# A change to a kernel

A Trainium2 kernel in raw Bass. Each change is traced through the code before it is run; then its result is given, and at the end why.

## The inputs

From the reference program:

~~~python
kernel_name = 'mk_decoder_preln_d2_seqx_r8_99a5a8'
~~~

The reference program's inputs, by name, type and shape:

~~~text
x: float32 [4, 256, 256]
ctx_2048: float32 [4, 256, 256]
itok_BxS_13_99985: int32 [4, 256]
L0_attn_Wqkv: float32 [256, 768]
L0_attn_Wo: float32 [256, 256]
L0_ffn_Wg: float32 [16, 256]
L0_ffn_W1: float32 [16, 176, 256]
L0_ffn_W3: float32 [16, 176, 256]
L0_ffn_W2: float32 [16, 256, 176]
L0_ffn_Ws1: float32 [352, 256]
L0_ffn_Ws3: float32 [352, 256]
L0_ffn_Ws2: float32 [256, 352]
L1_attn_w_qkv: float32 [768, 256]
L1_attn_w_proj: float32 [256, 256]
L1_ffn_w_gate: float32 [1024, 256]
L1_ffn_w_up: float32 [1024, 256]
L1_ffn_w_down: float32 [256, 1024]
L1_ffn_ln_weight: float32 [1024]
~~~

## The kernel

This version passes the check below. Parts that the changes do not touch are left out, as marked.

~~~python
from contextlib import ExitStack
import numpy as np
import concourse.bass as bass
from concourse import mybir
ALU = mybir.AluOpType
ACT = mybir.ActivationFunctionType
AX = mybir.AxisListType
F32 = mybir.dt.float32
F16 = mybir.dt.float16
BF16 = mybir.dt.bfloat16
I32 = mybir.dt.int32
U32 = mybir.dt.uint32
RADD = bass.bass_isa.ReduceOp.add
RMAX = bass.bass_isa.ReduceOp.max
P = 128
B, S, D = 4, 256, 256
T = B * S
KT = D // P
JT = S // P
H, HD = 16, 16
# ... lines 21 to 34 left out
ROUND = 12582912.0
# ... lines 36 to 40 left out
ITS = 2 * B
# ... lines 42 to 81 left out
def turn_bank(it):
    return 0 if it == ITS - 1 else 7
# ... lines 84 to 122 left out
        self.sem, self.per = sem, per
    def at(self, turn, k):
        return turn * self.per + k
def decoder(nc, x, tok, w0, wg, ctxT, w1, w3, w2, tern, lnw, const, ident16, sel0, out):
    ctx = ExitStack()
    with ctx:
        cursor = [-(-nc.sbuf_base // 32) * 32]
        def sb(name, shape, dt, at=None):
            size = int(np.prod(shape[1:])) * {F32: 4, F16: 2, BF16: 2, I32: 4}[dt]
            if at is None:
                at = cursor[0]
                cursor[0] += -(-size // 32) * 32
            t = nc.alloc_sbuf_tensor_at(name, shape, dt, offset=at)
            assert at + size <= nc.sbuf_usable_end, (name, at + size)
            return t
        def sig(name, per=1):
            return Signal(ctx.enter_context(nc.semaphore(name)), per)
        xs = sb("xs", [P, 2 * B, D], F32)
# ... lines 141 to 146 left out
        half = sb("half", [P, 11], F32)
# ... lines 148 to 169 left out
        sels = sb("sels", [P, MOE_PAD], F16)
        yah = sb("yah", [P, 3, KT, S], F16)
        yal = sb("yal", [P, 3, KT, S], F16)
        qTs, kTs = zip(*[(sb(f"qT{n}", [P, H // 2, S], F16), sb(f"kT{n}", [P, H // 2, S], F16)) for n in range(2)])
        pk0 = sb("pk0", [P, 2, 2, 512], F32)
        pk1e = sb("pk1e", [P, 2, 512], F32)
        qst = sb("qst", [P, JT, H, 64], F16)
        kst = sb("kst", [P, JT, H, 64], F16)
        vts = [sb(f"vt{n}", [P, JT, H, 32], F32) for n in range(2)]
        st = sb("st", [P, 2, JT, 6], F32)
# ... lines 180 to 185 stand in the diff
        yTl = sb("yTl", [P, KT, S], F16)
        ra_at = cursor[0]
        rA = sb("rA", [P, 512], F32)
        rB = sb("rB", [P, 512], F32)
        rr_at = cursor[0]
        rr = sb("rr", [P, JT, 512], F32)
        pk1o = sb("pk1o", [P, 2, 512], F32)
        pk1 = (pk1e, pk1o)
        nmx = sb("nmx", [P, JT, H], F32)
        mtok = sb("mtok", [P, JT, 2, 64], BF16)
# ... lines 196 to 243 left out
        cs, cq, ce, cm = [sb(name, [P, B, KT, D], F32, at=w_at + n * 2 * W_COLS + free_at)
                          for n, name in enumerate(("cs", "cq", "ce", "cm"))]
# ... lines 246 to 263 left out
        ps = ctx.enter_context(nc.psum_tensor("ps", [P, 8, 512], F32))
# ... lines 265 to 286 left out
        k_const = sig("k_const")
        w0_hi = sig("w0_hi")
        w0_lo = sig("w0_lo")
        c_amax = sig("c_amax")
        c_all = sig("c_all")
        c_done = sig("c_done")
        c_hi = sig("c_hi")
        c_lo = sig("c_lo")
        t_ok = sig("t_ok")
        stats = sig("stats")
        moments = sig("moments")
# ... lines 298 to 303 stand in the diff
        fT = sig("fT")
        f_hi = sig("f_hi")
        f_lo = sig("f_lo")
        qkv_ok = sig("qkv_ok", 2)
        rope_ok = sig("rope_ok", 2)
        qk_hi = sig("qk_hi", 2)
        v_ok = sig("v_ok", 2)
        qk_st = sig("qk_st", 2)
        st_T = sig("st_T", 4)
        st_a = sig("st_a", 2)
        st_d = sig("st_d", 2)
# ... lines 315 to 329 left out
        q_ok = sig("q_ok")
# ... lines 331 to 371 left out
        fr_T = sig("fr_T")
        fr_ev = sig("fr_ev")
        block = ctx.enter_context(nc.Block())
        x_v = x.rearrange("b (j p) d -> p b j d", p=P)
        out_v = out.rearrange("b (j p) d -> p b j d", p=P)
        xb = xs[:, :, :].rearrange("p (b j) d -> p b j d", b=B)
        order = [("head", 0), ("head", 1)]
        for it in range(ITS):
            order += [("router", it - 1)] * (1 <= it <= B)
            order += [("ffn", 0), ("ffn", 1)] * (it == ITS - 1)
# ... lines 382 to 387 stand in the diff
            order += [("output", it) if it < B else ("tail", it - B)]
        f_turn = {key: n for n, key in enumerate(order)}
        order = []
        for it in range(ITS):
            order += [("head", it + 1)] * (B <= it + 1 < ITS) + [("context", it) if it < B else ("output", it - B)]
        q_turn = {key: n for n, key in enumerate(order)}
        order = []
        for it in range(ITS - 1):
            order += [("head", it + 1)] * (it + 1 >= B) + [("output", it - B)] * (it >= B)
        order += [("ffn", 0), ("ffn", 1), ("output", B - 1), ("ffn", 2), ("ffn", 3)]
        r_turn = {key: n for n, key in enumerate(order)}
# ... lines 399 to 421 left out
            sp.dma_start(cd[:, :, :, :], ctxT).then_inc(d_cd.sem, 16)
            sp.dma_start(lnwb[:, :], lnw[None, :].to_broadcast([P, INNER])).then_inc(d_lnw.sem, 16)
            with sp.Fori(0, B) as b:
                sp.wait_ge(f_add.sem, 2 * b + 2)
                sp.dma_start(out_v[:, bass.ds(b, 1)], xb[:, bass.ds(b, 1)]).then_inc(d_out.sem, 16)
            sp.wait_ge(d_out.sem, 16 * B)
        @block.gpsimd
        def _(g):
            def rsqrt_ln(kind, b):
                ln = ln_turn[kind, b]
# ... lines 432 to 438 stand in the diff
                g.wait_ge(wst_hi.sem, q + 1)
                _, high, low = slice_of(q)
                for a in range(0, W_SLICE, LOW_PIECE):
                    cols = slice(a, a + LOW_PIECE)
                    last = g.tensor_tensor(low[:, cols], stage[:, q % STAGES, cols], high[:, cols], ALU.subtract)
                last.then_inc(wst_lo.sem, 1)
            def limited(it, n):
                for par in range(2):
                    g.wait_ge(p_ok.sem, p_ok.at(it, 2 * n + par + 1))
                    part = pk1[n // 3][:, par, :].rearrange("p (h q) -> p h q", q=P) if n % 3 == 0 else \
# ... lines 449 to 456 left out
            def ternary(n):
# ... lines 458 to 460 left out
                if n == 0:
                    g.tensor_scalar(wms[:, 0:1], wsc[:, 0:1], 1.0 / (QKV * D), 1e-5, ALU.mult, ALU.max)
                    stepped(g.tensor_scalar(wms[:, 1:2], aall[:, 2:3], 1.0 / (D * D), 1e-5, ALU.mult, ALU.max))
                else:
                    stepped(g.tensor_scalar(wms[:, n + 1:n + 2], wsc[:, 0:1], 1.0 / (INNER * D), 1e-5, ALU.mult, ALU.max))
                ks = slice(0, 2) if n == 0 else slice(n + 1, n + 2)
                g.tensor_tensor(winv[:, ks], wms[:, ks], half[:, 2:2 + ks.stop - ks.start], ALU.pow).then_inc(t_scale.sem, 1)
# ... lines 468 to 470 left out
                for a, z, k in parts:
                    last = g.tensor_scalar(w[:, a:z], w[:, a:z], winv[:, k:k + 1], ROUND, ALU.mult, ALU.add)
# ... lines 473 to 477 left out
                g.tensor_scalar(wt0[:, :] if n == 0 else wt[:, n - 1, :], w, -ROUND, 1.0, ALU.add, ALU.mult).then_inc(tern_q.sem, 1)
            def products(t, c):
# ... lines 480 to 485 left out
                g.tensor_tensor(fw[:, j, c * 512:(c + 1) * 512], fh[:, j, c * 512:(c + 1) * 512],
                                lnwb[:, c * 512:(c + 1) * 512], ALU.mult).then_inc(f_w.sem, 1)
            def inverse_root(t):
                j = t % 2
                g.wait_ge(f_sq.sem, t + 1)
                stepped(g.tensor_tensor(sse[:, j:j + 1], ssq[:, j:j + 1], half[:, 10:11], ALU.add))
                g.tensor_tensor(rms[:, j:j + 1], sse[:, j:j + 1], half[:, 0:1], ALU.pow).then_inc(f_p.sem, 1)
# ... lines 493 to 502 left out
            def cleared():
                g.memset(half[:, 0:2], -0.5)
                g.memset(half[:, 2:8], -1.0)
                g.memset(half[:, 8:10], LN_EPS)
                g.memset(half[:, 10:11], RMS_EPS)
# ... lines 508 to 526 left out
            rsqrt_ln("head", 0)
            context_maximum()
            context_split()
            rsqrt_ln("head", 1)
            for q in range(6):
                split_lo(q)
            rsqrt_ln("context", 0)
            rsqrt_ln("head", 2)
            split_lo(6)
            rsqrt_ln("router", 0)
# ... lines 537 to 540 left out
            rsqrt_ln("context", 1)
            rsqrt_ln("head", 3)
            rsqrt_ln("router", 1)
# ... lines 544 to 552 left out
            rsqrt_ln("context", 2)
            limited(3, 0)
            rsqrt_ln("head", 4)
            rsqrt_ln("router", 2)
# ... lines 557 to 563 left out
            rsqrt_ln("context", 3)
            limited(4, 0)
            rsqrt_ln("head", 5)
            rsqrt_ln("router", 3)
# ... lines 568 to 575 left out
            rsqrt_ln("tail", 0)
            limited(5, 0)
            rsqrt_ln("head", 6)
# ... lines 579 to 586 left out
            rsqrt_ln("tail", 1)
            limited(6, 0)
            rsqrt_ln("head", 7)
# ... lines 590 to 597 left out
            rsqrt_ln("tail", 2)
# ... lines 599 to 602 left out
            rsqrt_ln("tail", 3)
# ... lines 604 to 628 left out
        def _(pe):
            def turn32(src, ready, value, bank=7):
                pe.wait_ge(ready, value)
                for kt in range(KT):
                    for j in range(JT):
                        mm = pe.transpose(ps[:, bank, kt * S + j * P:kt * S + (j + 1) * P],
                                          src[:, j, kt * P:(kt + 1) * P], ident)
                mm.then_inc(fT.sem, 1)
            def awake(bank, count):
                for _ in range(count):
                    pe.matmul(ps[:, bank, :], idb[:, :], selh[:, 0:4, :], start=True, stop=True, skip_group_check=True)
            def awake_first(bank, count):
                pe.wait_ge(k_pool.sem, 1)
                for _ in range(count):
                    pe.matmul(ps[:, bank, 0:2 * P], ctk[:, 0, :], ctk[:, :, :], start=True, stop=True, skip_group_check=True)
            def turn16(src, ready, value, bank=7):
                pe.wait_ge(ready.sem, value)
                for kt in range(KT):
                    for j in range(JT):
                        mm = pe.transpose(bank16(bank)[:, kt * S + j * P:kt * S + (j + 1) * P],
                                          src[:, j, kt * P:(kt + 1) * P], id16[:, :])
                mm.then_inc(q_T.sem, 1)
            def three(out_ap, lh, ll, rh, rl):
                terms = [(lh, rh), (lh, rl), (ll, rh)]
                for n, (a, c) in enumerate(terms):
# ... lines 654 to 677 left out
            def scores_max(it, n):
# ... lines 679 to 692 left out
                elif n >= 3:
                    pe.wait_ge(mx_ok.sem, mx_ok.at(it, 2 * (n - 3) + 2))
                elif n < 2 and it:
                    pe.wait_ge(p_ok.sem, p_ok.at(it - 1, 10 + 2 * n))
                elif n == 2 and it:
# ... lines 698 to 701 left out
                for par in range(2):
                    bank = ps[:, first + par, :].rearrange("p (h k) -> p h k", k=width)
                    pe.matmul(bank[:, :, width - P:width], idb[:, :], mask_qk[:, 0:len(tiles), :],
                              start=True, stop=False, skip_group_check=True)
                for i, h in enumerate(tiles):
# ... lines 707 to 726 left out
            def scores_exp(it, n):
# ... lines 728 to 733 left out
                elif it == ITS - 1 and n == 1:
                    pe.wait_ge(f_lo.sem, f_turn["tail", B - 2] + 1)
# ... lines 736 to 738 left out
                for par in range(2):
                    if is_limited(it):
                        break
                    bank = ps[:, first + par, :].rearrange("p (h q) -> p h q", q=width)
                    pe.matmul(bank[:, :, 0:P], idb[:, :], mask_kq[:, 0:len(tiles), :],
                              start=True, stop=False, skip_group_check=True)
                for i, h in enumerate(tiles):
                    for part in range(2):
                        for par in range(2):
                            r = 64 * par
                            dst = ps[:, first + par, i * width:(i + 1) * width]
                            if part == 0:
                                pe.matmul(dst, selh[r:r + 48, h + par, :], mT[r:r + 48, q0:S],
                                          start=(is_limited(it) and i == 0), stop=False, skip_group_check=True)
                            else:
                                mm = pe.matmul(dst, kT[r:r + 48, h // 2, kt * P:(kt + 1) * P],
# ... lines 755 to 780 left out
            def back(it, h):
# ... lines 782 to 784 left out
                elif not is_mixed(it) and it:
                    pe.wait_ge(lg_d.sem, it)
                for grp in range(2):
                    for j in range(JT):
                        mm = pe.transpose(ps[:, back_bank(it), grp * S + j * P:grp * S + (j + 1) * P],
                                          oTs[:, grp, j * P:(j + 1) * P], ident)
                mm.then_inc(oo_ps.sem, 1)
            def first_turn(it):
                if it == ITS:
                    return
                if 1 < it <= B + 1:
                    pe.wait_ge(x_ok.sem, 2 * (it - 1))
                elif it > B + 1:
                    pe.wait_ge(f_lo.sem, f_turn["tail", it - B - 2] + 1)
# ... lines 799 to 805 stand in the diff
                    turn16(qh, hq_ok, it - B + 1)
            def project(it, j):
                if it == ITS:
                    return
                if j == 0:
                    pe.wait_ge(f_lo.sem if it < B else q_ev.sem, (f_turn if it < B else q_turn)["head", it] + 1)
                    if it == 0:
                        pe.wait_ge(w0_lo.sem, 1)
                    if it == B:
                        pe.wait_ge(tern_q.sem, 1)
                else:
# ... lines 817 to 820 left out
                for bank, a, z in ((6, 0, 512), (7, 512, QKV)):
                    if it < B:
                        mm = three(ps[:, bank, 0:z - a], lh, ll, lambda kt: W(w0h, kt, a, z), lambda kt: W(w0l, kt, a, z))
                    else:
                        for kt in range(KT):
                            mm = pe.matmul(ps[:, bank, 0:z - a], lh(kt), wt0[:, kt * QKV + a:kt * QKV + z],
                                           start=(kt == 0), stop=(kt == 1))
                mm.then_inc(qkv_ok.sem, 1)
            def router_turned(it):
                pe.wait_ge(ctk_ok.sem, it)
                if not is_mixed(it):
                    pe.wait_ge(mx_ok.sem, mx_ok.at(it + 1, 12))
                for j in range(JT):
# ... lines 834 to 840 stand in the diff
                for j in range(JT):
                    rows = slice(j * P, (j + 1) * P)
                    mm = three(ps[:, back_bank(b + 1), j * E0:(j + 1) * E0],
                               lambda kt: yah[:, s, kt, rows], lambda kt: yal[:, s, kt, rows],
                               lambda kt: WG(w0h, kt), lambda kt: WG(w0l, kt))
                mm.then_inc(lg_ok.sem, 1)
            def gate(n):
                kind, b, p = pair_of(n)
                turn = n - ALL_MOE
                if n == 0:
# ... lines 851 to 855 left out
                elif turn < 2:
                    pe.wait_ge(e_hc.sem, ALL_MOE)
                elif turn == 2:
# ... lines 859 to 863 left out
                if p == 0:
                    pe.wait_ge(f_lo.sem, f_turn["router" if kind == "moe" else "tail", b] + 1)
# ... lines 866 to 872 left out
            def first_product(n, which, bank, ready):
                kind, b, p = pair_of(n)
                s = slot_of(kind, b)
                for par in range(tiles_of(n)):
                    for m, (a, c) in enumerate(((0, 0), (0, 1), (1, 0))):
                        for kt in range(KT):
                            w = (wh, wl)[a][which][:, kt * MOE_PAD + (2 * p + par) * P:kt * MOE_PAD + (2 * p + par + 1) * P] \
                                if kind == "moe" else (ch, cl)[a][:, p, kt, par * P:(par + 1) * P]
                            mm = pe.matmul(ps[:, bank, par * S:(par + 1) * S], w, (yah, yal)[c][:, s, kt, :],
# ... lines 882 to 893 left out
            def down(n):
                kind, b, p = pair_of(n)
                last = tiles_of(n) - 1
                if kind == "moe":
# ... lines 898 to 900 left out
                    bank, first, final = 1, p == 0, n + 1 == pairs_upto(kind, b)
                    terms = [(hh[:, n % 2], w2h), (hh[:, n % 2], w2l), (hl[:, n % 2], w2h)]
                else:
# ... lines 904 to 906 left out
                    bank, first, final = gate_bank(n), True, True
                    terms = [(hs[:, n % 3], None)]
                for par in range(last + 1):
                    for j in range(JT):
                        for m, (inner, w) in enumerate(terms):
                            w = cd[:, p, par, :] if w is None else w[:, (2 * p + par) * D:(2 * p + par + 1) * D]
                            mm = pe.matmul(ps[:, bank, j * D:(j + 1) * D],
# ... lines 914 to 933 left out
            def gate_up(t, c):
# ... lines 935 to 944 left out
                elif t == FFN_WIDE:
# ... lines 946 to 954 left out
            def rounded_turned(b):
                bank = rounded_bank(b)
# ... lines 957 to 960 left out
                for kt in range(KT):
                    for j in range(JT):
                        mm = pe.transpose(bank16(bank)[:, kt * S + j * P:kt * S + (j + 1) * P],
# ... lines 964 to 977 left out
            def ffn_down(t):
                if t:
                    pe.wait_ge(f_add.sem, t)
                if t == 2:
                    pe.wait_ge(f_lo.sem, f_turn["tail", B - 1] + 1)
# ... lines 983 to 987 left out
            def output_turned(it):
                turn32(o, o_ok.sem, o_ok.at(it, 2))
            def first_output(it):
                pe.wait_ge(f_lo.sem, f_turn["output", it] + 1)
# ... lines 992 to 997 left out
            def context_turned(it):
                turn16(qq, q_ok, it + 1)
            def context_products(it):
                if it == 0:
                    pe.wait_ge(c_done.sem, 1)
                pe.wait_ge(q_ev.sem, q_turn["context", it] + 1)
                for j in range(JT):
                    for kt in range(KT):
                        mm = pe.matmul(ps[:, 6 + j, kt * D:(kt + 1) * D], yTh[:, kt, j * P:(j + 1) * P],
                                       c8[:, it, kt, :], start=True, stop=True)
                mm.then_inc(xa_ok.sem, 1)
            def rounded_output_turned(it):
                turn16(qq, q_ok, it + 1, turn_bank(it))
            def ternary_output(it):
                pe.wait_ge(q_ev.sem, q_turn["output", it - B] + 1)
                for j in range(JT):
                    for kt in range(KT):
                        mm = pe.matmul(ps[:, out_bank(it), j * D:(j + 1) * D], yTh[:, kt, j * P:(j + 1) * P],
# ... lines 1016 to 1022 stand in the diff
                down_left(it - 1)
                gates(it, 0)
                if it == 1:
                    awake(1, 5)
                if it + 1 < B:
                    first_turn(it + 1)
                ups(it, 0)
                scores_exp(it, 1)
                outs(it, 0)
                if it + 1 < B:
# ... lines 1033 to 1249 left out
        def _(act):
            first_cols = KT * QKV
            def first_weights_high(part):
                cols = (slice(0, first_cols), slice(first_cols, 2080))[part]
                act.wait_ge((d_wqkv, d_w0)[part].sem, (16, 32)[part])
                act.activation(w0h[:, cols], w0s[:, cols], ACT.Copy).then_inc(w0_hi.sem, 1)
            def masks_made():
                act.wait_ge(d_c.sem, 16)
                act.activation(idb[:, :], ident, ACT.Copy)
                act.activation(mask_qk[:, :, :], cst[:, None, C_QK:C_QK + P].to_broadcast([P, 4, P]), ACT.Copy)
                act.activation(mask_kq[:, :, :], cst[:, None, C_KQ:C_KQ + P].to_broadcast([P, 4, P]), ACT.Copy)
                act.activation(selh[:, :, :], cst[:, C_SELH:C_SELH + H, None].to_broadcast([P, H, P]),
                               ACT.Copy).then_inc(k_const.sem, 1)
# ... lines 1263 to 1268 stand in the diff
            def output_high(it):
                split_hi("output", it, yTh[:, :, :])
            def rounded_rows(kind, b):
                src, dst, ready = {"head": (y, qh, hq_ok), "output": (o, qq, q_ok), "ffn": (y, qh, fr_ok)}[kind]
                act.wait_ge(r_sc.sem, r_turn[kind, b] + 1)
                if r_turn[kind, b]:
                    older, n = next(key for key in r_turn if r_turn[key] == r_turn[kind, b] - 1)
                    act.wait_ge({"head": hq_ok, "output": q_ok, "ffn": fr_ok}[older].sem,
                                {"head": n - B + 1, "output": n + B + 1, "ffn": n + 1}[older])
                for j in range(JT):
                    last = act.activation(qf[:, j, :], src[:, j, :], ACT.Copy, scale=sc[:, j:j + 1], bias=ROUND)
                last.then_inc(r_q.sem, 1)
                act.wait_ge(r_q.sem, r_turn[kind, b] + 1)
                act.activation(dst[:, :, :], qf[:, :, :], ACT.Copy, bias=-ROUND).then_inc(ready.sem, 1)
            def quantised(kind, b, bank=7):
                act.wait_ge(q_T.sem, q_turn[kind, b] + 1)
                act.activation(yTh[:, :, :], bank16(bank)[:, 0:KT * S].rearrange("p (k t) -> p k t", k=KT),
                               ACT.Copy).then_inc(q_ev.sem, 1)
            def experts_hi(kind, b, bank):
                older = last_read_of(kind, b)
                if older is not None and older[0] == "moe":
                    act.wait_ge(e_b.sem, pairs_upto(*older))
                elif older is not None:
                    act.wait_ge(e_a.sem, pairs_upto(*older))
                split_hi("router" if kind == "moe" else "tail", b, yah[:, slot_of(kind, b), :, :], bank)
            def stacks(it, j):
# ... lines 1295 to 1301 left out
                act.activation(vts[it % 2][:, j, :, 0:HD], ps[:, 7, 0:D].rearrange("p (h c) -> p h c", h=H), ACT.Copy,
                               scale=1.0 if it < B else scalh[:, it % 2, j:j + 1]).then_inc(v_ok.sem, 1)
# ... lines 1304 to 1330 left out
            def exponentials(it, n):
# ... lines 1332 to 1334 left out
                for par in range(2):
                    dst = pk1[n // 3][:, par, :] if n % 3 == 0 else pk0[:, n % 3 - 1, par, :]
                    act.activation(dst, ps[:, exp_bank(it, n) + par, :], ACT.Exp,
                                   scale=float(HD) ** -0.5).then_inc(p_ok.sem, 1)
            def first_turn(it):
                if it < B:
                    split_hi("head", it, yTh[:, :, :])
                elif it < ITS:
                    quantised("head", it)
# ... lines 1344 to 1355 left out
            def magnitudes(n):
                act.wait_ge(d_ts.sem, 16 * (n + 1))
                cuts = (0, 768, 1536, 2048) if n == 0 else (0, 1024, 2048)
                for i, (a, z) in enumerate(zip(cuts, cuts[1:])):
# ... lines 1360 to 1388 left out
            def silu(t, c):
# ... lines 1390 to 1392 left out
                act.activation(fs[:, j, c * 512:(c + 1) * 512], ps[:, ffn_banks(t, c)[0], :], ACT.Silu,
                               scale=gg[:, b % 2, 0, j:j + 1]).then_inc(f_sil.sem, 1)
            def squares(t):
                j = t % 2
                act.wait_ge(f_h.sem, f_h.at(t, 2))
                act.activation(fsq[:, j, :], fh[:, j, :], ACT.Square, scale=float(INNER) ** -0.5,
                               accum_out=ssq[:, j:j + 1]).then_inc(f_sq.sem, 1)
            def rounded(t):
# ... lines 1401 to 1404 left out
                for c in range(2):
                    act.activation(ff[:, j, c * 512:(c + 1) * 512], fw[:, j, c * 512:(c + 1) * 512], ACT.Copy,
                                   scale=gd[:, j:j + 1], bias=ROUND).then_inc(f_q.sem, 1)
            def down(t):
                for c in range(2):
                    act.wait_ge(f_qT.sem, f_qT.at(t, c + 1))
                    act.activation(fqT[:, t % 2, 4 * c:4 * c + 4, :],
                                   ps[:, FFN_TURN + c, :].rearrange("p (c t) -> p c t", c=4),
                                   ACT.Copy, bias=-ROUND).then_inc(f_ev.sem, 1)
            def phase_a(it):
                routes = 1 <= it <= B
                high_left(it - 1)
                exponentials(it, 0)
                sil(it, 0)
                if it + 1 < B:
                    first_turn(it + 1)
                exponentials(it, 1)
                if it + 1 >= B:
# ... lines 1423 to 1428 stand in the diff
                if it == 2:
                    magnitudes(0)
                if it < 2:
                    slices(9 * it)
                sil(it, 2)
                if routes:
                    router_exp(it - 1)
                exponentials(it, 3)
                turned(it, 0)
                stacks(it + 1, 0)
# ... lines 1439 to 1463 left out
            def phase_b0(it):
                sil(it, 7)
                output_high(it)
                if it == 0:
                    slices(6)
                sil(it, 8)
                quantised("context", it)
                if it == 0:
                    slices(7)
                    slices(8)
                sil(it, 9)
                if it:
                    router_turned(it - 1)
# ... lines 1477 to 1482 stand in the diff
                sil(it, 12)
            def phase_b1(it):
                b = it - B
                sil(it, 7)
                rounded_rows("output", b)
                quantised("output", b, turn_bank(it))
                sil(it, 8)
                sil(it, 9)
                if b == 0:
                    router_turned(it - 1)
                if it + 1 < ITS:
# ... lines 1494 to 1511 stand in the diff
            maxima_high(0)
            maxima_turned(0)
            for it in range(B):
                phase_a(it)
                phase_b0(it)
            for it in range(B, ITS - 1):
                phase_a(it)
                phase_b1(it)
            last = ITS - 1
            rounded_rows("ffn", 0)
            exponentials(last, 0)
            exponentials(last, 1)
            exponentials(last, 2)
            sil(last, 0)
            exponentials(last, 3)
# ... lines 1527 to 1529 left out
            rounded_turned(0)
            turned(last, 1)
            silu(0, 0)
            rounded_rows("ffn", 1)
            rounded_turned(1)
            sil(last, 1)
            sil(last, 2)
            rounded_rows("output", B - 1)
            quantised("output", B - 1, turn_bank(last))
            sil(last, 3)
            silu(0, 1)
# ... lines 1541 to 1546 stand in the diff
            sil(ITS, 1)
            silu(2, 1)
            rounded(0)
            squares(1)
            squares(2)
            silu(3, 0)
            down(0)
            silu(3, 1)
            sil(ITS, 2)
            sil(ITS, 3)
            rounded(1)
# ... lines 1558 to 1588 left out
        def _(dve):
# ... lines 1590 to 1599 left out
            def to_e4m3_part(out16, src, e, m, part):
                if part == 0:
                    return TS(e.bitcast(U32), src.bitcast(U32), 0x7F800000, None, ALU.bitwise_and)
                if part == 1:
                    return TS(m, e, FP8_LEAST, FP8_ROUND, ALU.max, ALU.mult)
# ... lines 1605 to 1607 left out
            def moments_of(kind, b):
                ln = ln_turn[kind, b]
                if ln < 2:
                    dve.wait_ge((d_x, d_rest)[ln].sem, 16)
                for j in range(JT):
                    last = dve.bn_stats(st[:, ln % 2, j, :], tile_of(b % B, j))
                last.then_inc(stats.sem, 1)
                dve.wait_ge(stats.sem, ln + 1)
                for j in range(JT):
                    last = dve.bn_aggr(mv[:, ln % 2, j, :], st[:, ln % 2, j, :])
                last.then_inc(moments.sem, 1)
            def normalised(kind, b, dst=y, own=True):
                ln = ln_turn[kind, b]
                dve.wait_ge(rstd_ok.sem, ln + 1)
                if dst is y:
                    older = ("head", B) if (kind, b) == ("context", B - 1) else \
                        ("head", b - 1) if kind == "head" and b > B else \
                        (("head", ITS - 1) if b == 0 else ("ffn", b - 1)) if kind == "ffn" else None
                    if older:
                        dve.wait_ge(r_q.sem, r_turn[older] + 1)
                for j in range(JT):
                    last = TS(dst[:, j, :], tile_of(b % B, j), mv[:, ln % 2, j, 0:1], rstd[:, ln % 2, j:j + 1],
# ... lines 1630 to 1636 stand in the diff
                dve.wait_ge(d_c.sem, 16)
                dve.tensor_copy(gm[:, :, 4:12], cst[:, None, C_PAD:C_PAD + 8].to_broadcast([P, JT, 8]))
                dve.tensor_copy(mk[:, :, 16:20], cst[:, None, C_PAD:C_PAD + 4].to_broadcast([P, JT, 4]))
            def token_experts():
                dve.wait_ge(d_sel.sem, 32)
                dve.memset(tge[:, :, 0:1], 1.0)
                dve.memset(tge[:, :, E1:E1 + 1], 0.0)
                link(dve.tensor_copy(tkf[:, :], tki[:, :]))
                for e in range(1, E1):
                    last = TS(tge[:, :, e], tkf[:, :], float(e * (VOCAB // E1)), None, ALU.is_ge)
# ... lines 1647 to 1652 left out
            xj = lambda b: xs[:, 2 * b:2 * b + 2, :]
# ... lines 1654 to 1659 left out
            def context_scaled():
                dve.wait_ge(c_all.sem, 1)
                link(TS(cam[:, :], cam2[:, :], 1e-6, None, ALU.max))
                TS(csw[:, :, :, :].rearrange("p e k n -> p (e k n)"), cam[:, :], 1.0 / FP8_MAX, None, ALU.mult)
                link(dve.reciprocal(cri[:, :], cam[:, :]))
                link(TS(cam2[:, :], cri[:, :], FP8_MAX, None, ALU.mult))
                link(TT(blocks(cq), blocks(cs), cam2[:, :, None].to_broadcast([P, 16, P]), ALU.mult))
# ... lines 1667 to 1672 left out
            def split_lo(kind, b, dst, high, bank=7):
                dve.wait_ge(f_hi.sem, f_turn[kind, b] + 1)
                TT(dst, ps[:, bank, :].rearrange("p (k t) -> p k t", k=KT), high, ALU.subtract).then_inc(f_lo.sem, 1)
            def experts_lo(kind, b, bank):
                s = slot_of(kind, b)
                split_lo("router" if kind == "moe" else "tail", b, yal[:, s, :, :], yah[:, s, :, :], bank)
            def int8(kind, b, src, scales):
# ... lines 1680 to 1684 left out
                TS(sd[:, 0:2], sf[:, 0:2], 1.0 / 127.0, None, ALU.mult)
                link(dve.reciprocal(ri[:, 0:2], sf[:, 0:2]))
                for worth, w in scales:
                    TS(worth, sd[:, 0:2], wms[:, w:w + 1], None, ALU.mult)
                TS(sc[:, 0:2], ri[:, 0:2], 127.0, None, ALU.mult).then_inc(r_sc.sem, 1)
# ... lines 1690 to 1714 left out
            def normal(it, h):
                if it > B:
                    dve.wait_ge(r_q.sem, r_turn["output", it - 1 - B] + 1)
                dve.wait_ge(oo_ps.sem, oo_ps.at(it, h + 1))
                heads = ps[:, back_bank(it), :].rearrange("p (g j h c) -> p g j h c", g=2, j=JT, h=4)
                for j in range(JT):
                    last = dve.reciprocal(rc[:, j, :, :], heads[:, :, j, :, HD])
                link(last)
                for j in range(JT):
                    last = TT(o[:, j, P * h:P * h + P].rearrange("p (g h c) -> p g h c", g=2, h=4), heads[:, :, j, :, 0:HD],
# ... lines 1725 to 1731 stand in the diff
                    if it == B:
                        dve.wait_ge(t_scale.sem, 1)
                    int8("head", it, y, [(scalh[:, it % 2, :], 0)])
            def first_low(it):
                if it < B:
                    split_lo("head", it, yTl[:, :, :], yTh[:, :, :])
            def queries_keys(it, j):
                if it == ITS:
                    return
                dve.wait_ge(qkv_ok.sem, qkv_ok.at(it, j + 1))
                if it < B:
                    qk = ps[:, 6, :].rearrange("p (h c) -> p h c", c=HD)
                    cosb = cst[:, None, C_COS + HD * j:C_COS + HD * (j + 1)].to_broadcast([P, 2 * H, HD])
                    TT(rA[:, :].rearrange("p (h c) -> p h c", c=HD), qk, cosb, ALU.mult)
                    pairs = lambda t: t.rearrange("p (h c two) -> p h c two", c=HD // 2, two=2)
                    for s_ in range(2):
                        sinb = cst[:, C_SIN + HD * j:C_SIN + HD * (j + 1)].rearrange("p (c two) -> p c two", two=2)[:, None, :, s_]
                        last = TT(pairs(rB[:, :])[:, :, :, s_], pairs(ps[:, 6, :])[:, :, :, 1 - s_],
                                  sinb.to_broadcast([P, 2 * H, HD // 2]), ALU.mult)
                    link(last)
                    TT(rr[:, j, :], rA[:, :], rB[:, :], ALU.add).then_inc(rope_ok.sem, 1)
                else:
                    TS(rr[:, j, :], ps[:, 6, :], scalh[:, it % 2, j:j + 1], None, ALU.mult).then_inc(rope_ok.sem, 1)
# ... lines 1755 to 1760 left out
            def router_groups(b):
# ... lines 1762 to 1764 left out
                link(TT(prob[:, :, :], lex[:, :, :], lrc[:, :, None].to_broadcast([P, JT, E0]), ALU.mult))
# ... lines 1766 to 1775 left out
            def router_experts(b):
                for j in range(JT):
                    last = TT(cw[:, j, :].rearrange("p (g e) -> p g e", g=4), prob[:, j, :].rearrange("p (g e) -> p g e", g=4),
                              gs[:, j, :, None].to_broadcast([P, 4, 4]), ALU.mult)
# ... lines 1780 to 1794 left out
            def times_up(n):
# ... lines 1796 to 1799 left out
                TT(hs[:, n % 3, 0:w], hs[:, n % 3, 0:w], ps[:, up_bank(n), 0:w], ALU.mult).then_inc(e_hb.sem, 1)
            def times_share(n):
# ... lines 1802 to 1804 left out
                TT(hs[:, n % 3, 0:w], hs[:, n % 3, 0:w], ps[:, gate_bank(n), 0:w], ALU.mult).then_inc(e_hc.sem, 1)
# ... lines 1806 to 1809 left out
            def own_added(n):
# ... lines 1811 to 1817 left out
                for j in range(JT):
                    last = dve.scalar_tensor_tensor(tile_of(b, j), ps[:, gate_bank(n), j * D:(j + 1) * D],
                                                    toh[:, 2 * b + j, p:p + 1], tile_of(b, j), ALU.mult, ALU.add)
# ... lines 1821 to 1839 left out
            def mixture_ended(it):
                if is_mixture(it):
                    inner_low(MIXED[it][0] + MOE_PAIRS - 1)
                    experts_added(it - 2)
                    if it < ITS - 2:
                        moments_of("head", it + 2)
            def rounded_norm(b):
                normalised("ffn", b)
# ... lines 1848 to 1852 left out
            def inner(t, c):
# ... lines 1854 to 1858 left out
                dve.scalar_tensor_tensor(fh[:, j, cols], ps[:, ffn_banks(t, c)[1], :], gg[:, b % 2, 1, j:j + 1],
                                         fs[:, j, cols], ALU.mult, ALU.mult).then_inc(f_h.sem, 1)
# ... lines 1861 to 1864 left out
            def rounded(t):
# ... lines 1866 to 1868 left out
                link(TS(gb[:, one], ga[:, one], rms[:, one], 1e-5, ALU.mult, ALU.max))
                TS(gf[:, one], gb[:, one], wms[:, 4:5], 1.0 / 127.0, ALU.mult, ALU.mult)
# ... lines 1871 to 1873 left out
                TS(gd[:, one], gc[:, one], 127.0, rms[:, one], ALU.mult, ALU.mult).then_inc(f_g.sem, 1)
            def added(t):
                b, j = divmod(t, 2)
                dve.wait_ge(f_dn.sem, t + 1)
                dve.scalar_tensor_tensor(tile_of(b, j), ps[:, ffn_out_bank(t), 0:D], gf[:, j:j + 1], tile_of(b, j),
                                         ALU.mult, ALU.add).then_inc(f_add.sem, 1)
            def phase_a(it):
                routes = 1 <= it <= B
                if it == 0:
                    first_weights_low(1)
                mixture_ended(it - 1)
                if routes:
                    moments_of("router", it - 1)
                hb(it, 0)
                if it + 1 < B:
                    first_low(it + 1)
# ... lines 1890 to 1896 stand in the diff
                if it == 0:
                    context_scaled()
                own(it, 0)
                hb(it, 1)
                if routes:
                    experts_lo("moe", it - 1, 0)
                hc(it, 1)
                if routes:
                    router_scores(it - 1)
                if it + 1 >= B:
# ... lines 1907 to 1949 left out
            def phase_b0(it):
# ... lines 1951 to 1956 left out
                moments_of("context", b)
# ... lines 1958 to 1961 left out
                normalised("context", b)
# ... lines 1963 to 1965 left out
                if b < B - 2:
                    moments_of("head", b + 2)
# ... lines 1968 to 1984 left out
            def phase_b1(it):
                b = it - B
                output_rounded(it)
                hb(it, 7)
                maximum(it + 1, 2)
                hc(it, 7)
                own(it, 7)
                maximum(it + 1, 3)
                ternary_added(it)
                hb(it, 8)
# ... lines 1995 to 2001 stand in the diff
                hb(it, 9)
                maximum(it + 1, 5)
                hc(it, 9)
                own(it, 9)
                maxima_low(it + 1)
                hb(it, 10)
                hc(it, 10)
                experts_lo("hash", b, turn_bank(it))
                own(it, 10)
                ending(it)
            def output_low(it):
                split_lo("output", it, yTl[:, :, :], yTh[:, :, :])
            def output_added(b):
                dve.wait_ge(att_ok.sem, b + 1)
# ... lines 2016 to 2022 stand in the diff
                link(TS(sf[:, 0:4], am[:, 0:4], 1e-4, None, ALU.max))
                TS(sd[:, 0:4], sf[:, 0:4], 1.0 / FP8_MAX, None, ALU.mult)
                link(dve.reciprocal(ri[:, 0:4], sf[:, 0:4]))
                link(TS(sc[:, 0:4], ri[:, 0:4], FP8_MAX, None, ALU.mult))
                link(TT(four(cf), four(y), sc[:, 0:4, None].to_broadcast([P, 4, P]), ALU.mult))
                to_e4m3(qq[:, :, :].rearrange("p j d -> p (j d)"), cf[:, :, :].rearrange("p j d -> p (j d)"),
                        rA[:, :], rB[:, :]).then_inc(q_ok.sem, 1)
            def context_factors(b):
                for j in range(JT):
                    last = TT(cmb[:, j, :, :], sd[:, 2 * j:2 * j + 2, None].to_broadcast([P, KT, 2]), csw[:, b, :, :], ALU.mult)
                link(last)
            def context_added(b):
                dve.wait_ge(xa_ok.sem, b + 1)
                scaled = rr[:, :, :].rearrange("p j (k n c) -> p (j k n) c", k=KT, n=2)
                link(TT(scaled, ps[:, 6:8, :].rearrange("p j (k n c) -> p (j k n) c", k=KT, n=2),
                        cmb[:, :, :, :].rearrange("p j k n -> p (j k n)")[:, :, None].to_broadcast([P, 8, P]), ALU.mult))
                link(TT(xj(b), xj(b), rr[:, :, 0:D], ALU.add))
                TT(xj(b), xj(b), rr[:, :, D:2 * D], ALU.add).then_inc(x_ok.sem, 1)
                dve.wait_ge(x_ok.sem, 2 * b + 2)
            def output_rounded(it):
                dve.wait_ge(o_ok.sem, o_ok.at(it, 2))
                int8("output", it - B, o, [(scal[:, :], 1)])
            def ternary_added(it):
                b = it - B
                dve.wait_ge(att_ok.sem, it + 1)
                for j in range(JT):
                    last = dve.scalar_tensor_tensor(tile_of(b, j), ps[:, out_bank(it), j * D:(j + 1) * D], scal[:, j:j + 1],
                                                    tile_of(b, j), ALU.mult, ALU.add)
                last.then_inc(xt_ok.sem, 1)
# ... lines 2052 to 2058 stand in the diff
            token_experts()
            context_amax()
            queries_keys(0, 1)
            for j in range(JT):
                low_parts(0, j)
            maximum(0, 0)
            moments_of("head", 1)
            for n in range(1, 6):
                maximum(0, n)
            maxima_low(0)
            first_norm(1)
# ... lines 2070 to 2079 left out
            rounded_norm(1)
            own(last, 1)
            normal(last, 1)
            output_rounded(last)
            inner(0, 0)
            hb(last, 1)
            hb(last, 2)
            hb(last, 3)
            inner(0, 1)
            ternary_added(last)
# ... lines 2090 to 2096 stand in the diff
            largest(0)
            rounded(0)
            inner(2, 0)
            own(last, 4)
            hb(ITS, 0)
            moments_of("ffn", 2)
            inner(2, 1)
            hb(ITS, 1)
            own(ITS, 1)
            largest(1)
# ... lines 2107 to 2180 left out
~~~

## The check

Each version is built for the chip and then run in the instruction-level simulator with its race detector on. The run must end, and the outputs must be finite and agree with the reference within bounds. A version can fail by a data race, a semaphore race, a deadlock, NaN or inf, wrong values, a read of memory that it has not written, or a refusal by the build. The simulator fills memory that was never written with NaN and refuses most reads of bytes that still belong to an earlier tile.

## Change 1, to the kernel above

~~~diff
--- before.py
+++ after.py
@@ -180,6 +180,8 @@
         mv = sb("mv", [P, 2, JT, 2], F32)
         ve = sb("ve", [P, 2, JT], F32)
         rstd = sb("rstd", [P, 2, JT], F32)
+        nsh = sb("nsh", [P, 2, JT], F32)
+        nmr = sb("nmr", [P, 2, JT], F32)
         y = sb("y", [P, JT, D], F32)
         yr = sb("yr", [P, JT, D], F32)
         yTh = sb("yTh", [P, KT, S], F16)
@@ -298,6 +300,8 @@
         veps = sig("veps")
         rstd_ok = sig("rstd_ok")
         y_ok = sig("y_ok")
+        ya_ok = sig("ya_ok")
+        shift_ok = sig("shift_ok")
         x_ok = sig("x_ok")
         xm_ok = sig("xm_ok")
         xt_ok = sig("xt_ok")
@@ -382,6 +386,10 @@
             order += [("context", it) if it < B else ("tail", it - B)] + [("head", it + 2)] * (it + 2 < ITS)
         order += [("ffn", 2), ("ffn", 3)]
         ln_turn = {key: n for n, key in enumerate(order)}
+        def by_scalar(kind, b):
+            return kind in ("router", "tail") or kind == "head" and b < B
+        ya_turn = {key: n for n, key in enumerate([key for key in order if by_scalar(*key)])}
+        y_turn = {key: n for n, key in enumerate([key for key in order if not by_scalar(*key)])}
         order = [("head", 0)]
         for it in range(ITS):
             order += [("head", it + 1)] * (it + 1 < B) + [("router", it - 1)] * (1 <= it <= B)
@@ -432,7 +440,14 @@
                 g.wait_ge(moments.sem, ln + 1)
                 g.tensor_tensor(ve[:, ln % 2, :], mv[:, ln % 2, :, 1], half[:, 8:10], ALU.add).then_inc(veps.sem, 1)
                 g.wait_ge(veps.sem, ln + 1)
+                older = [key for key in ln_turn if ln_turn[key] == ln - 2 and by_scalar(*key)]
+                if older:
+                    g.wait_ge(ya_ok.sem, ya_turn[older[0]] + 1)
                 g.tensor_tensor(rstd[:, ln % 2, :], ve[:, ln % 2, :], half[:, 0:2], ALU.pow).then_inc(rstd_ok.sem, 1)
+                if by_scalar(kind, b):
+                    g.tensor_tensor(nsh[:, ln % 2, :], mv[:, ln % 2, :, 0], half[:, 2:4], ALU.mult)
+                    g.wait_ge(rstd_ok.sem, ln + 1)
+                    g.tensor_tensor(nmr[:, ln % 2, :], nsh[:, ln % 2, :], rstd[:, ln % 2, :], ALU.mult).then_inc(shift_ok.sem, 1)
             def split_lo(q):
                 if q == 6:
                     g.wait_ge(m_ok.sem, 2)
@@ -799,7 +814,7 @@
                 if it < B:
                     if it == 0:
                         pe.wait_ge(d_c.sem, 16)
-                    turn32(y, y_ok.sem, ln_turn["head", it] + 1)
+                    turn32(y, ya_ok.sem, ya_turn["head", it] + 1)
                 else:
                     if it > B + 1:
                         awake(7, 10)
@@ -834,7 +849,7 @@
                     mm = pe.transpose(bank16(0)[:, j * P:(j + 1) * P], ctk[:, j, :], id16[:, :])
                 mm.then_inc(cw_T.sem, 1)
             def router_norm_turned(b):
-                turn32(yr, y_ok.sem, ln_turn["router", b] + 1, bank=0)
+                turn32(yr, ya_ok.sem, ya_turn["router", b] + 1, bank=0)
             def logits(b):
                 pe.wait_ge(f_lo.sem, f_turn["router", b] + 1)
                 s = slot_of("moe", b)
@@ -1016,7 +1031,7 @@
                                        wt0[:, 1536 + kt * D:1536 + (kt + 1) * D], start=(kt == 0), stop=(kt == 1))
                 mm.then_inc(att_ok.sem, 1)
             def tail_turned(it):
-                turn32(yr, y_ok.sem, ln_turn["tail", it - B] + 1, turn_bank(it))
+                turn32(yr, ya_ok.sem, ya_turn["tail", it - B] + 1, turn_bank(it))
             def phase_a(it):
                 routes = 1 <= it <= B
                 scores_exp(it, 0)
@@ -1263,6 +1278,20 @@
             def context_high():
                 act.wait_ge(d_ctx.sem, 16)
                 act.activation(ch[:, :, :, :], cs[:, :, :, :], ACT.Copy).then_inc(c_hi.sem, 1)
+            def normed(kind, b):
+                ln = ln_turn[kind, b]
+                dst = y if kind == "head" else yr
+                act.wait_ge(shift_ok.sem, ya_turn[kind, b] + 1)
+                if kind == "head" and b == 1:
+                    act.wait_ge(fT.sem, f_turn["head", 0] + 1)
+                elif kind == "head" and b:
+                    act.wait_ge(q_ok.sem, b - 1)
+                elif kind != "head" and (kind, b) != ("router", 0):
+                    act.wait_ge(fT.sem, f_turn[(kind, b - 1) if b else ("router", B - 1)] + 1)
+                for j in range(JT):
+                    last = act.activation(dst[:, j, :], xs[:, 2 * (b % B) + j, :], ACT.Identity,
+                                          scale=rstd[:, ln % 2, j:j + 1], bias=nmr[:, ln % 2, j:j + 1])
+                last.then_inc(ya_ok.sem, 1)
             def split_hi(kind, b, dst, bank=7):
                 act.wait_ge(fT.sem, f_turn[kind, b] + 1)
                 act.activation(dst, ps[:, bank, :].rearrange("p (k t) -> p k t", k=KT), ACT.Copy).then_inc(f_hi.sem, 1)
@@ -1423,6 +1452,7 @@
                     rounded_rows("head", it + 1)
                     first_turn(it + 1)
                 if routes:
+                    normed("router", it - 1)
                     experts_hi("moe", it - 1, 0)
                 sil(it, 1)
                 exponentials(it, 2)
@@ -1477,6 +1507,8 @@
                 maxima_high(it + 1)
                 sil(it, 10)
                 maxima_turned(it + 1)
+                if it < 2:
+                    normed("head", it + 2)
                 if it == 3:
                     magnitudes(1)
                 sil(it, 11)
@@ -1494,18 +1526,21 @@
                     maxima_high(it + 1)
                     maxima_turned(it + 1)
                 sil(it, 10)
+                normed("tail", b)
                 experts_hi("hash", b, turn_bank(it))
                 if b < 2:
                     magnitudes(b + 2)
                 sil(it, 11)
                 sil(it, 12)
             first_weights_high(0)
+            normed("head", 0)
             first_turn(0)
             masks_made()
             first_weights_high(1)
             context_high()
             stacks(0, 0)
             stacks(0, 1)
+            normed("head", 1)
             for u in range(2):
                 turned_queries(0, u)
                 turned_keys(0, u)
@@ -1541,6 +1576,7 @@
             squares(0)
             silu(1, 0)
             silu(1, 1)
+            normed("tail", B - 1)
             experts_hi("hash", B - 1, turn_bank(last))
             silu(2, 0)
             sil(ITS, 0)
@@ -1630,7 +1666,7 @@
                               ALU.subtract, ALU.mult)
                 last.then_inc(y_ok.sem, 1)
                 if own:
-                    dve.wait_ge(y_ok.sem, ln + 1)
+                    dve.wait_ge(y_ok.sem, y_turn[kind, b] + 1)
             def tile_of(b, j):
                 return xs[:, 2 * b + j, :]
             def constants_made():
@@ -1725,7 +1761,7 @@
                               rc[:, j, :, :, None].to_broadcast([P, 2, 4, HD]), ALU.mult)
                 last.then_inc(o_ok.sem, 1)
             def first_norm(it):
-                if it == ITS:
+                if it < B or it == ITS:
                     return
                 normalised("head", it, y, it >= B)
                 if it >= B:
@@ -1890,7 +1926,7 @@
                 elif it + 1 < ITS:
                     first_norm(it + 1)
                 if routes:
-                    normalised("router", it - 1, yr, False)
+                    pass
                 hc(it, 0)
                 if it + 1 < B:
                     queries_keys(it + 1, 0)
@@ -1995,7 +2031,6 @@
                 moments_of("tail", b)
                 maximum(it + 1, 4)
                 hc(it, 8)
-                normalised("tail", b, yr, False)
                 own(it, 8)
                 if b == 0:
                     router_experts(it - 1)
@@ -2016,7 +2051,7 @@
                 TT(xj(b), xj(b), ps[:, 6, :].rearrange("p (j d) -> p j d", j=JT), ALU.add).then_inc(x_ok.sem, 1)
                 dve.wait_ge(x_ok.sem, 2 * b + 1)
             def context_quantised(b):
-                dve.wait_ge(y_ok.sem, ln_turn["context", b] + 1)
+                dve.wait_ge(y_ok.sem, y_turn["context", b] + 1)
                 if b == B - 1:
                     dve.wait_ge(hq_ok.sem, 1)
                 link(dve.tensor_reduce(am[:, 0:4], four(y), AX.X, ALU.max, apply_absolute_value=True))
@@ -2052,7 +2087,6 @@
                 dve.wait_ge(xt_ok.sem, b + 1)
             moments_of("head", 0)
             constants_made()
-            normalised("head", 0, y, False)
             first_weights_low(0)
             first_low(0)
             queries_keys(0, 0)
@@ -2090,7 +2124,6 @@
             moments_of("tail", B - 1)
             inner(1, 0)
             own(last, 2)
-            normalised("tail", B - 1, yr, False)
             inner(1, 1)
             own(last, 3)
             experts_lo("hash", B - 1, turn_bank(last))
~~~

### Trace

1. The hunks in order.
 - SBUF gains nsh and nmr, [P,2,2] F32, 16 B each padded to 32.
 - Semaphores ya_ok and shift_ok are added.
 - by_scalar, ya_turn and y_turn split the norm turns.
 - Pool's rsqrt_ln gains a ya_ok wait, an nsh product, a rstd_ok wait and an nmr product.
 - Three of PE's turn32 calls wait on ya_ok.
 - ACT gains `normed`, called in phase_a, phase_b0, phase_b1, the preamble (heads 0 and 1) and the last turn.
 - DVE's own wait uses y_turn, and first_norm returns for it < B.
 - DVE loses the router, tail and head 0 normalisations. context_quantised waits on y_turn.

2. Turn numbers. ln_turn runs h0=0, h1=1, c0=2, h2=3, r0=4, c1=5, h3=6, r1=7, c2=8, h4=9, r2=10, c3=11, h5=12, r3=13, t0=14, h6=15, t1=16, h7=17, t2=18, f0=19, f1=20, t3=21, f2=22, f3=23. ya_turn is then h0, h1, h2, r0, h3, r1, r2, r3, t0 to t3 = 0 to 11. ACT issues h0 and h1 (preamble), h2 (phase_b0(0)), r0 (phase_a(1)), h3 (phase_b0(1)), r1, r2, r3, then the tails. The sequences are equal. y_turn is c0, c1, c2, h4, c3, h5, h6, h7, f0 to f3; DVE makes h4 in phase_a(3), before c3 in phase_b0(3). These counts agree too.

3. Operands. `half[:, 2:4]` is -1.0 through `g.memset(half[:, 2:8], -1.0)`, so nsh = -mean and nmr = -mean·rstd. Identity with a [P,1] scale and bias gives x·rstd - mean·rstd, the old value up to rounding. The Trainium skill's ScalarE page gives func(scale·in + bias), with per-partition pointers allowed for both. All of it is in SBUF, so Pool may write it. The growth is 64 B per partition.

4. Is rstd or nmr overwritten while ACT reads it? At ln=3 (h2), older is h1, and Pool waits for ya_ok ≥ 2 before `rstd[:, 1, :]`. At ln=4, turn 2 is c0, which DVE reads; r0's moments come after that read on DVE, as they did before. nmr[0] was last used at turn 0, whose ya_ok ≥ 1 Pool already demanded at turn 2. These rewrites are guarded.

5. Is mv rewritten before Pool reads the mean for nsh? For h1 (slot 1), the next writer is h2's bn_aggr in DVE phase_b0(0). DVE passes first_low(1) in phase_a(0) first, whose f_hi wait chains through fT, ya_ok and shift_ok back to Pool. A middle case, r1 (7) to h4 (9), goes through experts_lo in phase_a(2). A late one, t2 (18) to f1 (20), goes through experts_lo("hash", 2). The mv rewrites close through those f_hi waits.

6. Pool's new neighbours: pow increments rstd_ok, then nsh is issued with no increment, then `g.wait_ge(rstd_ok.sem, ln + 1)`, then nmr reads nsh. Does the wait cover nsh? It is met by pow, issued before nsh, so no semaphore orders the nsh write before nmr's read. The rest of the Pool code puts a wait at such places (veps, `stepped`). The Trainium skill's GPSIMD page says that each core takes up an instruction after its own share of the one before, and that stale reads concern partitions a different core wrote. Here each core reads its own partitions. This is an exposed pair that a detector might report; on that page's account it is not stale data.

7. Destinations. Head 1 writes y after fT of head 0 (PE has read y). Head 2 waits q_ok ≥ 1, which follows context_quantised(0) reading y; head 3 waits q_ok ≥ 2. Router 0 is the first writer of yr, and the later ones wait for the preceding fT. DVE's normalised("context", 0) overwrites y after first_low(1), which implies fT of head 1. No overlap shows.

8. The start, by engine. ACT: first_weights_high(0), normed h0 (shift_ok ≥ 1), first_turn(0), masks_made, first_weights_high(1), context_high, stacks(0,0), stacks(0,1), normed h1, then turned_queries(0,u), turned_keys(0,u), maxima_high(0). Head 0's chain is DVE moments_of("head", 0), Pool, ACT, PE, ACT, with no loop, so h0 gets through.

9. What does normed h1 wait for? `act.wait_ge(shift_ok.sem, 2)`. The second increment is in Pool's rsqrt_ln("head", 1), behind `g.wait_ge(moments.sem, ln + 1)` = 2. The only source of that value is DVE's moments_of("head", 1). DVE's printed order is queries_keys(0,1), low_parts(0,j), `maximum(0, 0)`, `moments_of("head", 1)`. No hunk moves it.

10. What does maximum(0, 0) need? Its body is left out, but scores_max paces its banks by mx_ok, so maximum consumes the scores PE forms in PSUM. The attention products read kT at rows r:r+48, and `qTs, kTs` are SBUF tensors filled from the transposed stacks. Could another engine fill them for it=0? PE cannot write SBUF and Pool cannot read PSUM. DVE's last printed calls before maximum(0, 0) are queries_keys and low_parts, whose work comes before the transpose. The evacuation is ACT's turned_queries(0,u) and turned_keys(0,u), now queued behind normed h1.

11. The cycle: ACT normed h1 → shift_ok 2 → Pool → moments 2 → DVE moments h1 → maximum(0,0) → PE scores_max(0,0) → qT and kT → ACT turned_queries and turned_keys → behind normed h1. ACT takes its stream in order, so no timing breaks it. Before the change nothing on ACT at this point needed head 1's moments; DVE's first_norm(1) came after maxima_low(0).

12. The other calls, briefly. normed h2 sits after maxima_turned(1) in phase_b0(0), while DVE has h2's moments in phase_b0(0) as well. normed r0 in phase_a(1) needs moments r0, near the start of DVE phase_a(1). Much of their surroundings is left out, and neither is reached.

13. Weighing. Values, space, turn numbers and buffer reuse hold. The nsh to nmr pair is a possible race report, already at head 0, but same-core order on Pool makes it uncertain. The cycle in the preamble holds on every schedule. The forecast is a hang with ACT at its shift_ok ≥ 2 wait; a race report on nsh is the second candidate.

Verdict before the run: it deadlocks (chance of passing: 4 in 100).

### Result

The version failed with a data race.

~~~text
RaceCondition: Single-core race (core 0)
READ(nsh_95) without proper synchronization with prior op WRITE(nsh_95) which is Pool instruction #21, but this READ is only synchronized with Pool instructions through #20.
Prior Instruction I-264 :  PL TensorTensor out=[dt.float32@nsh_95_set:[[4, 128], [1, 2]]] in=[dt.float32@mv_92_set:[[8, 128], [2, 2]], dt.float32@half_56_set+2:[[11, 128], [1, 2]]] op=AluOpType.mult 
Current Instruction I-266 :  PL TensorTensor wait:S[rstd_ok]>=1 out=[dt.float32@nmr_96_set:[[4, 128], [1, 2]]] in=[dt.float32@nsh_95_set:[[4, 128], [1, 2]], dt.float32@rstd_94_set:[[4, 128], [1, 2]]] op=AluOpType.mult  update:S[shift_ok]++1
~~~

## Trying a fix

Step 6 found the pair: I-264, Pool #21, writes nsh; I-266 waits only for rstd_ok ≥ 1, raised by pow, #20. Issuing nsh before pow makes that wait cover both, without another semaphore. Steps 9 to 11's cycle needs normed("head", 1) after `maxima_turned(0)`.

~~~diff
--- before.py
+++ after.py
@@ -444,7 +444,8 @@
                 if older:
                     g.wait_ge(ya_ok.sem, ya_turn[older[0]] + 1)
+                if by_scalar(kind, b):
+                    g.tensor_tensor(nsh[:, ln % 2, :], mv[:, ln % 2, :, 0], half[:, 2:4], ALU.mult)
                 g.tensor_tensor(rstd[:, ln % 2, :], ve[:, ln % 2, :], half[:, 0:2], ALU.pow).then_inc(rstd_ok.sem, 1)
                 if by_scalar(kind, b):
-                    g.tensor_tensor(nsh[:, ln % 2, :], mv[:, ln % 2, :, 0], half[:, 2:4], ALU.mult)
                     g.wait_ge(rstd_ok.sem, ln + 1)
                     g.tensor_tensor(nmr[:, ln % 2, :], nsh[:, ln % 2, :], rstd[:, ln % 2, :], ALU.mult).then_inc(shift_ok.sem, 1)
@@ -1541,5 +1542,4 @@
             stacks(0, 0)
             stacks(0, 1)
-            normed("head", 1)
             for u in range(2):
                 turned_queries(0, u)
@@ -1547,4 +1547,5 @@
             maxima_high(0)
             maxima_turned(0)
+            normed("head", 1)
             for it in range(B):
                 phase_a(it)
~~~

Pow now follows nsh in Pool's queue, so rstd_ok covers both inputs of nmr, and the reuse of nsh stays behind the ya_ok waits. Head 1 is normalised after the queries and keys that maximum(0, 0) needs, yet before first_turn(1) in ACT's phase_a(0). Counts and space do not change. The main risk is the tail: if PE's left-out order puts tail_turned before the products that sil(it, 10) reads, ACT and PE deadlock. A pass is still the likelier result. Chance of passing: 66 in 100.

The patched version passed the check.

The pass confirms that the existing `rstd_ok` wait covers `nsh` once `nsh` is issued before pow, and the tail deadlock feared in the forecast did not occur; the patched version was not run on a chip. The patch cures the race. No run tested moving `normed("head", 1)` alone, and its need rests on the left-out body of `maximum`.

## Why change 1 failed

The deciding rule comes from the message: a Pool read of what an earlier Pool instruction wrote needs an explicit drain, or a wait that covers that write, be it on that instruction's completion, on that of a later Pool compute instruction, or on a signal that chains back to one of these. Before the change the wait on `veps` directly followed the instruction that raised it. Harm on a chip is unclear: each core reads what it wrote, and the Trainium skill's GPSIMD page measured a stale read across different cores.

The trace in hindsight. Step 6 named the exact pair and saw that the wait "is met by pow, issued before nsh". It then closed on "on that page's account it is not stale data". The page states a hazard between cores, and the check includes a race detector. Pool waits on `veps` before reading `ve`, in this same function and on the same partitions; that line shows the discipline expected.

Step 13 therefore ranked the pair as only "a possible race report". It is certain at head 0, before `shift_ok` first reaches 1, while the hang of steps 8 to 11 needs `shift_ok` at 2. The race is met first on every schedule.

The cycle through `normed("head", 1)` was not shown by a run. It follows from the printed order, with the body of `maximum` left out, so it is likely. The patched version does not have it, since that call now stands after `maxima_turned(0)`. The turn counts of step 2 recount correctly.

To carry over. When a Pool instruction is added between a signalling instruction and the wait on its signal, check that every input of the instruction after the wait that Pool wrote, and that no other wait covers, was written at or before the one that increments. Rank such a pair by the first call that runs it.
